# A change to a kernel

A Trainium2 kernel in raw Bass. Each change is traced through the code before it is run; then its result is given, and at the end why.

## The inputs

From the reference program:

~~~python
kernel_name = 'mk_early_fusion_d1_tok_img768_r4_377022'
~~~

The reference program's inputs, by name, type and shape:

~~~text
x: float32 [32, 3, 64, 64]
txt: float32 [32, 32, 192]
L0_tok_gamma: float32 [3840]
L0_tok_beta: float32 [3840]
L0_tok_W: float32 [3840, 192]
L0_tok_b: float32 [192]
L0_attn_w_qkv: float32 [192, 576]
L0_attn_w_proj: float32 [192, 192]
L0_attn_b_proj: float32 [192]
L0_attn_temperature: float32 [12, 1, 1]
L0_ffn_b2: float32 [192]
L0_ffn_W1: int32 [768, 192]
L0_ffn_b1: int32 [768]
L0_ffn_W2: int32 [192, 768]
L0_ffn_gelu_lut: int32 [64]
~~~

## The kernel

This version passes the check below. Parts that the changes do not touch are left out, as marked.

~~~python
import struct
from contextlib import ExitStack
import concourse.bass as bass
from concourse import mybir
ALU = mybir.AluOpType
ACT = mybir.ActivationFunctionType
AX = mybir.AxisListType
F32 = mybir.dt.float32
BF16 = mybir.dt.bfloat16
I32 = mybir.dt.int32
ds = bass.ds
P = 128
NB = 32
NTOK = 48
NPATCH = 4
E = 192
EC = 96
C2 = E // EC
T = NTOK // 4
TT = NPATCH
NROW = NB * NTOK
PIX = 16
WIN = PIX + 2
CH = 3
ROWS = CH * WIN
NXM = 6
NA = WIN // NXM
KC = WIN * NXM
NCH = NA * CH
# ... lines 30 to 33 left out
PATCH_DIM = PIX * PIX * 15
SHIFTS = ((0, 0), (0, -1), (0, 1), (-1, 0), (1, 0))
NS = len(SHIFTS)
ORDER = (0, 1, 2, 3, 4)
ALL, FIRST, REST = range(6), range(3), range(3, 6)
SP_WEIGHTS = ((0, ALL), (2, ALL), (3, REST), (4, ALL))
ACT_WEIGHTS = ((1, ALL), (3, FIRST))
HEADS = 12
D = 16
PAIRS = HEADS // 2
KPAD = 64
SCALE = D ** -0.5
NI = NB // 2
EPS = 1e-5
F = 768
FC = F // P
SIGN = (1, 3, 5)
LUT = 64
GT = 4
NG = T // GT
NORM_ACT = 3
NGT = GT * P
MAGIC = 1.5 * 2.0 ** 23
S_IN = 0.02
M1 = 0.02 * 0.01 / 0.05
# ... lines 59 to 66 stand in the diff
TEXT_AFTER = (0, 0, 0, 8)
TEXT_EARLY = 6
TOGETHER = ((0, 1), (2,), (3,))
BIAS_BETWEEN = ((4, 5, 6, 7), (8, 9), (10, 11))
Y_BANKS = (0, 1, 3, 7, 0, 1)
B_QT = 2
# ... lines 73 to 78 stand in the diff
def exists(i):
    return 0 <= i < NI
def placement(s, xm):
    oy, ox = SHIFTS[s]
    a0 = 0 if xm - 1 - ox >= 0 else 1
    x0 = NXM * a0 + xm - 1 - ox
    return x0, a0, (PIX - 1 - x0) // NXM + 1, NXM * (1 + oy) + xm
def bits(value):
    return struct.unpack("<I", struct.pack("<f", value))[0] >> 16
def two_counts(first, second):
    return struct.unpack("<f", struct.pack("<I", bits(second) << 16 | bits(first)))[0]
def build(nc, x, txt, gamma, beta, w_tok, b_tok, w_qkv, w_proj, b_proj, temp, b2, w1, b1, w2, lut, out):
    with ExitStack() as ctx:
        def sb(name, shape, dt=F32):
            return ctx.enter_context(nc.sbuf_tensor(name, shape, dt))
        def sem(name):
            return ctx.enter_context(nc.semaphore(name))
        ps = ctx.enter_context(nc.psum_tensor("ps", [P, 8, 512], F32))
        psb = ps[:, :, :].bitcast(BF16)
        ident = sb("ident", [P, P])
        identb = sb("identb", [P, P], BF16)
        ones = sb("ones", [P, P])
        onesb = sb("onesb", [P, 2, P], BF16)
        zcol = sb("zcol", [P, ROWS])
        place = sb("place", [WIN, NPL])
# ... lines 104 to 114 left out
        warm = sb("warm", [P, 1])
# ... lines 116 to 136 left out
        var1 = sb("var1", [P, T])
        less_mean = sb("less_mean", [P, T])
        text_off = sb("text_off", [P, T])
        rstd = sb("rstd", [P, T])
        hnt_mem = sb("hnt_mem", [P, C2 * NB * KPAD])
        hnt = hnt_mem[0:EC, :].rearrange("p (c n) -> p c n", c=C2)
        wqkv = sb("wqkv", [EC, C2, 3 * E])
        wp = sb("wp", [EC, C2, E])
        bp = sb("bp", [P, E])
        q_ab = sb("q_ab", [P, 2, 4 * NTOK + KPAD - NTOK])
        q_c = sb("q_c", [P, 2, 2 * NTOK + KPAD - NTOK])
        vb = sb("vb", [P, 2, 2, 2, PAIRS, 2, D])
# ... lines 149 to 151 left out
        pt = wa_mem[:, 0:at_sm].rearrange("p (b j m k) -> p b j m k", b=2, j=PAIRS, m=2)
# ... lines 153 to 156 left out
        pr = xs_mem[:, 0:4 * HEADS * KPAD].rearrange("p (b n k) -> p b n k", b=4, n=HEADS)
        rs = sb("rs", [P, 2, HEADS])
        aot = xc_mem[0:EC, 0:C2 * NROW].rearrange("p (c n) -> p c n", c=C2)
# ... lines 160 to 172 left out
        b1i = sb("b1i", [P, FC], I32)
        b1f = sb("b1f", [P, FC])
        tfast = sb("tfast", [P, FC])
        afast = sb("afast", [P, FC])
        tall = sb("tall", [P, FC, LUT])
        w1i = sb("w1i", [P, FC, E], I32)
        w1b = sb("w1b", [P, FC, E], BF16)
        w1t = sb("w1t", [EC, C2, FC, P], BF16)
        w2i = sb("w2i", [EC, C2, F], I32)
        w2b = sb("w2b", [EC, C2, F], BF16)
        w2t = sb("w2t", [P, FC, E], BF16)
# ... lines 184 to 196 left out
        qt = sb("qt", [EC, 2, C2, NGT], BF16)
        g = xs_mem[:, 0:FC * NGT].bitcast(BF16).rearrange("p (b n k) -> p b n k", b=2, n=FC)
# ... lines 199 to 209 left out
        dmask_ready = sem("dmask_ready")
        exp_table = sem("exp_table")
        sqrt_table = sem("sqrt_table")
# ... lines 213 to 250 left out
        q_ready = sem("q_ready")
        k_ready = sem("k_ready")
        v_ready = sem("v_ready")
        scores_ps = sem("scores_ps")
        masked = sem("masked")
# ... lines 256 to 262 left out
        pt_ready = sem("pt_ready")
        o_ps = sem("o_ps")
        aot_ready = sem("aot_ready")
# ... lines 266 to 268 left out
        wsum_bank = sem("wsum_bank")
# ... lines 270 to 297 left out
        def window(t):
            at = PIX * t - 1
            parts = {0: ((1, NXM - 1), (NXM, WIN - NXM)), TT - 1: ((0, WIN - NXM), (WIN - NXM, NXM - 1))}.get(t, ((0, WIN),))
            return [(d0, n, xs_rows[:, :, at + d0:at + d0 + n]) for d0, n in parts]
# ... lines 302 to 314 left out
        hnt_tok = hnt[:, :, :].rearrange("p c (b n) -> p c b n", n=KPAD)[:, :, :, 0:NTOK].rearrange(
# ... lines 316 to 328 left out
        def place_weights(eng, s, parts):
            eng.wait_ge(wa_zero[s], 1)
            for xm in parts:
                x0, a0, na, at = placement(s, xm)
                eng.dma_start(wa[at:at + NXM * (PIX - 1) + 1:NXM, s, CH * a0:CH * (a0 + na), :].rearrange("p (a c) e -> p a (c e)", c=CH),
                              w_rows[:, x0:PIX:NXM, s * CH:s * CH + CH, :].rearrange("y x c e -> y x (c e)")).then_inc(w_in[s], 16)
        def hnt_copy(act, t, n):
            act.wait_ge(hnt_ps, n + 1)
            nc.scalar.copy(hnt_tok[:, :, t], ps[0:EC, n % 3, 0:2 * P].rearrange("p (c b q) -> p c b q", c=2, q=4)).then_inc(hnt_ready, 1)
# ... lines 338 to 344 left out
        def normalize(t):
            nc.vector.tensor_scalar(hn[:, t], h[:, t], mv[:, t, 0:1], rstd[:, t:t + 1],
                                    ALU.subtract, ALU.mult).then_inc(hn_ready, 1)
        def turn(pe, t, n):
# ... lines 349 to 354 left out
            for c in range(C2):
                last = nc.tensor.transpose(ps[0:EC, n % 3, c * P:(c + 1) * P], hn[:, t, c * EC:(c + 1) * EC], ident[:, :])
            last.then_inc(hnt_ps, 1)
        block = ctx.enter_context(nc.Block())
        @block.sync
        def _(sp):
# ... lines 361 to 366 left out
            for a, b, at in ((0, E, 0), (E + P, 2 * E, E), (E, E + P, 2 * P), (2 * E, 3 * E, 2 * E)):
                sp.dma_start(wqkv[:, :, at:at + b - a],
                             w_qkv.rearrange("(c p) n -> p c n", p=EC)[:, :, a:b]).then_inc(wqkv_in, 16)
            sp.dma_start(tempb[:, :], temp.rearrange("h a b -> (a b h)").partition_broadcast(P)).then_inc(temp_in, 16)
            sp.dma_start(bp[:, :], b_proj.partition_broadcast(P)).then_inc(bp_in, 16)
            sp.dma_start(wp[:, :, :], w_proj.rearrange("(c p) n -> p c n", p=EC)).then_inc(wp_in, 16)
            sp.dma_start(lutb[:, :], lut.partition_broadcast(P)).then_inc(lut_in, 16)
            sp.dma_start(b1i[:, :], b1.rearrange("(p i) -> p i", i=FC)).then_inc(b1_in, 16)
            sp.dma_start(w1i[:, :, :], w1.rearrange("(p i) e -> p i e", i=FC)).then_inc(w1_in, 16)
            sp.dma_start(b2b[:, :], b2.partition_broadcast(P)).then_inc(b2_in, 16)
            sp.dma_start(w2i[:, :, :], w2.rearrange("(c p) n -> p c n", p=EC)).then_inc(w2_in, 16)
# ... lines 378 to 387 left out
        def _(pool):
# ... lines 389 to 408 left out
            gp.memset(onesb[:, 1], 2.0)
            gp.memset(onesb[:, 0], 1.0).then_inc(consts_ready, 1)
# ... lines 411 to 414 left out
            then(gp.affine_select(out=eye[:, :], in_=eye[:, :], compare_op=ALU.not_equal, fill=1.0,
                                  base=-KPAD, pattern=[[-1, NTOK]], channel_multiplier=1))
            gp.memset(q_ab[:, :, 4 * NTOK:], 0.0)
            gp.memset(q_c[:, :, 2 * NTOK:], 0.0).then_inc(pads_zero, 1)
            gp.iota(kidx[:, :], pattern=[[1, LUT]], base=0, channel_multiplier=0).then_inc(pads_zero, 1)
            gp.memset(vb[:, :, :, :, :, :, :], 0.0).then_inc(pads_zero, 1)
            gp.memset(hnt[:, :, :].rearrange("p c (b n) -> p c b n", n=KPAD)[:, :, :, NTOK:KPAD], 0.0).then_inc(pads_zero, 1)
            pool.wait_ge(gbp_ready, 1)
            for n, s in enumerate(ORDER):
                pool.wait_ge(w_in[s], 16 * 6)
                scale = gbp[:, 0, s, 0:CP].unsqueeze(2).broadcast_to([KC, CP, E])
                if n == 0:
                    gp.tensor_tensor(we[:, 0:CP], wa[:, s, 0:CP], scale, ALU.mult).then_inc(folded, 1)
                else:
                    if n >= 2:
                        pool.wait_ge(folded, n)
                    gp.tensor_tensor(scaled[:, :, :], wa[:, s, 0:CP], scale, ALU.mult).then_inc(scaled_ready, 1)
                    pool.wait_ge(scaled_ready, n)
                    pool.wait_ge(folded, n)
                    gp.tensor_tensor(we[:, 0:CP], we[:, 0:CP], scaled[:, :, :], ALU.add).then_inc(folded, 1)
            pool.wait_ge(temp_in, 16)
            then(gp.tensor_tensor(dheads[:, :], eye[:, :].unsqueeze(1).broadcast_to([P, HEADS, NTOK]),
                                  tempb[:, :].unsqueeze(2).broadcast_to([P, HEADS, NTOK]), ALU.mult))
            then(gp.tensor_scalar(dheads[:, :], dheads[:, :], -1.0, 1.0, ALU.mult, ALU.add))
# ... lines 439 to 447 stand in the diff
            def add_bias(t):
                if t >= TT:
                    pool.wait_ge(text_ready, t - TT + 1)
                else:
                    pool.wait_ge(hn_ready, t + 1)
                gp.tensor_tensor(h[:, t], h[:, t], bp[:, :], ALU.add).then_inc(h_bias, 1)
            pool.wait_ge(bp_in, 16)
            pool.wait_ge(var_ready, 1)
            gp.tensor_tensor(rstd_t[:, :], var_t[:, :], mhalf[:, 0:TT], ALU.pow).then_inc(rstd_ready, 1)
            pool.wait_ge(lnv_ready, 1)
            gp.tensor_tensor(rstd[:, TT:T], var1[:, TT:T], mhalf[:, 0:T - TT], ALU.pow).then_inc(text_scaled, 1)
            pool.wait_ge(text_scaled, 1)
            pool.wait_ge(text_mean, 1)
            gp.tensor_tensor(text_off[:, TT:T], less_mean[:, TT:T], rstd[:, TT:T], ALU.mult).then_inc(text_scaled, 1)
            for n, tiles in enumerate(TOGETHER):
                lo, hi = tiles[0], tiles[-1] + 1
                pool.wait_ge(lnv_ready, n + 2)
                gp.tensor_tensor(rstd[:, lo:hi], var1[:, lo:hi], mhalf[:, 0:hi - lo], ALU.pow).then_inc(lns_ready, 1)
                for t in BIAS_BETWEEN[n]:
                    add_bias(t)
            def shift(i, buf):
                pool.wait_ge(max_ready, i + 1)
                gp.tensor_tensor(sm[:, buf], sm[:, buf],
                                 mx[:, buf].unsqueeze(2).broadcast_to([P, HEADS, NTOK]),
                                 ALU.subtract).then_inc(shifted, 1)
            def divide(i, buf):
                pool.wait_ge(rs_ready, i + 1)
# ... lines 475 to 489 stand in the diff
                for t in range(GT * gi, GT * gi + GT):
                    gp.tensor_tensor(h[:, t], h[:, t], cb[:, :], ALU.add).then_inc(h2_bias, 1)
                pool.wait_ge(h2_bias, GT * (gi + 1))
            def add_residual(gi):
                for k in range(2):
                    pool.wait_ge(yo_scaled, 2 * gi + k + 1)
                    r = slice(GT * gi + 2 * k, GT * gi + 2 * k + 2)
                    gp.tensor_tensor(yo[:, r], yo[:, r], h[:, r], ALU.add).then_inc(y_ready, 1)
            add_constant(0)
            add_constant(1)
            add_constant(2)
            add_residual(0)
            add_residual(1)
            pool.wait_ge(y_last, 2)
            pool.wait_ge(y_ready, 4)
            pool.dma_start(out_txt[:, 3], yo[3:P:4, TT:T, :]).then_inc(out_pool, 16)
            pool.wait_ge(out_pool, 16)
        @block.scalar
        def _(act):
            a = nc.scalar
            act.dma_start(gb[:, 0], gamma.rearrange("(y k) -> y k", y=PIX)).then_inc(gb_in, 16)
            act.dma_start(gb[:, 1], beta.rearrange("(y k) -> y k", y=PIX)).then_inc(gb_in, 16)
            load_rows(act, 2)
            load_rows(act, 3)
# ... lines 514 to 516 left out
            a.activation(warm[:, :], zcol[:, 0:1], ACT.Exp).then_inc(exp_table, 1)
# ... lines 518 to 557 left out
            for t in range(TT, T):
                a.activation(hn[:, t], h[:, t], ACT.Identity, bias=text_off[:, t:t + 1], scale=rstd[:, t:t + 1]).then_inc(text_ready, 1)
            for n in range(T):
                hnt_copy(act, n + TT if n < T - TT else n - (T - TT), n)
            def w_copy(u):
                act.wait_ge(wt_ps, u + 1)
                bank = WT_BANKS[u % 2]
                if u < 2:
                    a.copy(w1t[:, :, 3 * u:3 * u + 3, :].rearrange("p c n k -> p n c k"),
                           psb[0:EC, bank, 0:6 * P].rearrange("p (n c k) -> p n c k", n=3, c=C2)).then_inc(wt_ready, 1)
                else:
                    a.mul(w2t[:, u % 2:FC:2, :], psb[:, bank, 0:3 * E].rearrange("p (n e) -> p n e", n=3),
                          0.5 if u % 2 in SIGN else 1.0).then_inc(wt_ready, 1)
            def q_copy(i):
                gp = i // 2 % 2
                act.wait_ge(proj_ps, i + 2)
                if later(i, 4):
                    act.wait_ge(scores_ps, i - 2)
                a.mul(q_ab[:, gp, 0:4 * NTOK], ps[:, B_QA, 0:4 * NTOK], SCALE).then_inc(q_ready, 1)
                a.mul(q_c[:, gp, 0:2 * NTOK], ps[:, B_QA, AT_C:AT_C + 2 * NTOK], SCALE).then_inc(q_ready, 1)
            def v_copy(i):
                act.wait_ge(pv_ps, i + 2)
                if later(i, 4):
                    act.wait_ge(o_ps, i - 2)
                for eo in range(2):
                    rows = slice(KPAD * eo, KPAD * eo + KPAD)
                    a.copy(vb[rows, i // 2 % 2, :, :, :, eo, 0:D].rearrange("p b m j d -> p (b m j) d"),
                           ps[rows, B_QA:B_QB + 1, AT_V:AT_V + E].rearrange("p b (n d) -> p b n d", d=D)).then_inc(v_ready, 1)
            def exp(i, buf):
                act.wait_ge(shifted, i + 1)
                if later(i, 4):
                    act.wait_ge(pt_ps, 2 * (i - 3))
                a.activation(pr[:, i % 4, :, 0:NTOK], sm[:, buf], ACT.Exp).then_inc(probs_ready, 1)
            def pt_copy(i, buf):
                if later(i, 2):
                    act.wait_ge(o_ps, i - 1)
                for n, (bank, pairs) in enumerate(((B_PT + 1, slice(4, PAIRS)), (B_PT, slice(0, 4)))):
                    act.wait_ge(pt_ps, 2 * i + n + 1)
                    count = pairs.stop - pairs.start
# ... lines 597 to 603 stand in the diff
            act.wait_ge(pads_zero, 5)
# ... lines 605 to 635 stand in the diff
                a.sqrt(rstd[:, GT * gi:GT * gi + GT], rstd[:, GT * gi:GT * gi + GT]).then_inc(ln2s, 1)
            def ln2_norm(gi):
                act.wait_ge(rq_ready, 2 * (gi + 1))
                if gi >= 2:
                    act.wait_ge(qb_ready, gi - 1)
                for k in range(NORM_ACT):
                    t = GT * gi + k
                    a.activation(qn[:, gi % 2, k], h[:, t], ACT.Identity, bias=bq[:, t:t + 1],
                                 scale=rq[:, t:t + 1]).then_inc(qn_ready, 1)
            def qt_copy(gi):
                act.wait_ge(qt_ps, gi + 1)
                if gi >= 2:
                    act.wait_ge(f1_ps, FC * (gi - 1))
                a.copy(qt[:, gi % 2], psb[0:EC, B_QT, :].rearrange("p (c k) -> p c k", c=2)).then_inc(qt_ready, 1)
            def signs(gi, chunks=SIGN):
                for n in chunks:
                    job = FC * gi + n
                    act.wait_ge(f1_ps, job + 1)
                    if gi >= 2:
                        act.wait_ge(f2_ps, 2 * (gi - 1))
                    with act.If(n_steps < 2):
                        a.activation(g[:, gi % 2, n, :], ps[:, HID_BANKS[job % len(HID_BANKS)], :], ACT.Sign,
                                     bias=afast[:, n:n + 1]).then_inc(g_act, 1)
            def scale_out(gi):
# ... lines 660 to 670 left out
            signs(0, SIGN[:2])
            qt_copy(1)
            ln2_norm(2)
            signs(0, SIGN[2:])
# ... lines 675 to 680 left out
        def _(dve):
# ... lines 682 to 693 left out
            for rows, low, high, middle in ((slice(2, WIN - 2), 1.0, 4.0, 5.0), (slice(1, WIN - 1, PIX - 1), 1.0, 3.0, 4.0),
# ... lines 695 to 697 left out
                last = count[:, :, rows, WIN // 2 - 1:WIN // 2]
                if low:
                    v.memset(last, two_counts(high, low)).then_inc(count_ready, 1)
                else:
                    v.memset(last.bitcast(I32), bits(high)).then_inc(count_ready, 1)
            dve.wait_ge(gbw_zero, 1)
            for s, (oy, ox) in enumerate(SHIFTS):
                dve.wait_ge(gb_ps, ROW_SHIFTS.index(oy) + 1)
                v.tensor_copy(gbw[:, :, s, 1 + ox:1 + ox + PIX, :],
                              gb_bank(ROW_SHIFTS.index(oy))[:, :, :, s * CH:s * CH + CH]).then_inc(gbw_ready, 1)
# ... lines 708 to 755 left out
            v.tensor_scalar(var1[:, TT:T], mv[:, TT:T, 1], EPS, None, ALU.add).then_inc(lnv_ready, 1)
            def steps_of_table(part):
# ... lines 758 to 779 left out
                if part == 3:
                    then(v.tensor_scalar(tfast[:, :], b1f[:, :], -1.0, lcol[:, 1:2], ALU.mult, ALU.add))
                    v.tensor_scalar(afast[:, :], tfast[:, :], -1.0, 0.5, ALU.mult, ALU.add)
                    v.tensor_tensor(tall[:, :, :], thr[:, :].unsqueeze(1).broadcast_to([P, FC, LUT]),
                                    b1f[:, :].unsqueeze(2).broadcast_to([P, FC, LUT]), ALU.subtract)
# ... lines 785 to 792 left out
                    then(v.tensor_scalar(cbf[:, :], cbf[:, :], S_OUT, None, ALU.mult))
            dve.wait_ge(brow_ready, 1)
            dve.wait_ge(rstd_ready, 1)
            for n, tiles in enumerate(TOGETHER):
                lo, hi = tiles[0], tiles[-1] + 1
                for t in tiles:
                    dve.wait_ge(tok_ps, t + 1)
                    v.scalar_tensor_tensor(h[:, t], ps[:, 4 + t, 0:E], rstd_t[:, t:t + 1], brow[:, :],
                                           ALU.mult, ALU.add).then_inc(h_ready, 1)
                dve.wait_ge(h_ready, hi)
                layernorm_stats(tiles, then)
                v.tensor_scalar(var1[:, lo:hi], mv[:, lo:hi, 1], EPS, None, ALU.add).then_inc(lnv_ready, 1)
                steps_of_table(n)
                dve.wait_ge(lns_ready, n + 1)
                for t in tiles:
                    normalize(t)
            steps_of_table(3)
            steps_of_table(4)
            dve.wait_ge(dmask_ready, 6)
            def own_keys(i):
                dve.wait_ge(proj_ps, i + 2)
                if later(i, 4):
                    dve.wait_ge(scores_ps, i - 2)
                for keys, at, n in ((ks_ab[:, i // 2 % 2].rearrange("p b m n k -> p (b m) n k"), 0, 4), (ks_c[:, i // 2 % 2], AT_C, 2)):
# ... lines 817 to 827 stand in the diff
                dve.wait_ge(masked, i + 1)
                v.tensor_reduce(mx[:, buf], sm[:, buf], AX.X, ALU.max).then_inc(max_ready, 1)
            def row_sum(i, buf):
                dve.wait_ge(probs_ready, i + 1)
                if later(i, 2):
                    dve.wait_ge(divided, i - 1)
                v.tensor_reduce(rs[:, buf], pr[:, i % 4, :, 0:NTOK], AX.X, ALU.add).then_inc(summed, 1)
                dve.wait_ge(summed, i + 1)
# ... lines 836 to 853 stand in the diff
            n_steps = dve.value_load(steps_i[0:1, 0:1], min_val=0, max_val=LUT)
            dve.wait_ge(h_bias, T)
            def residual(u):
                r = slice(2 * u, 2 * u + 2)
                dve.wait_ge(y_ps, u + 1)
                v.tensor_tensor(h[:, r], h[:, r], ps[:, Y_BANKS[u], 0:2 * E].rearrange("p (t e) -> p t e", t=2),
                                ALU.add).then_inc(h2_ready, 1)
                dve.wait_ge(h2_ready, u + 1)
                for t in range(2 * u, 2 * u + 2):
                    v.bn_stats(stats[:, t, :], h[:, t]).then_inc(stats_ready, 1)
            def variances(gi):
                r = slice(GT * gi, GT * gi + GT)
                dve.wait_ge(stats_ready, GT * (gi + 1))
                for t in range(GT * gi, GT * gi + GT):
                    ins = v.bn_aggr(mv[:, t, :], stats[:, t, :])
                then(ins)
                v.tensor_scalar(rstd[:, r], mv[:, r, 1], EPS, None, ALU.add).then_inc(ln2v, 1)
            def factors(gi):
                r = slice(GT * gi, GT * gi + GT)
                dve.wait_ge(ln2s, gi + 1)
                then(v.reciprocal(rq[:, r], rstd[:, r]))
                then(v.tensor_scalar(rq[:, r], rq[:, r], 1.0 / S_IN, None, ALU.mult))
                v.scalar_tensor_tensor(bq[:, r], mv[:, r, 0], -1.0, rq[:, r], ALU.mult, ALU.mult).then_inc(rq_ready, 2)
                dve.wait_ge(rq_ready, 2 * (gi + 1))
# ... lines 878 to 889 left out
            def steps_of(gi, chunks=range(FC)):
                for n in chunks:
                    job = FC * gi + n
                    mine = n not in SIGN
                    done = g_dve if mine else g_act
                    same = [k for k in range(FC) if (k in SIGN) == (n in SIGN)]
                    count_of = len(same) * gi + same.index(n)
# ... lines 897 to 949 left out
        def _(pe):
            mm = nc.tensor.matmul
            tr = nc.tensor.transpose
            def keep_clock(n, bank):
                for _ in range(n):
                    mm(ps[:, bank, 0:P], ones[:, :], ones[:, :], start=True, stop=True)
            pe.wait_ge(ones_ready, 1)
            keep_clock(4, 0)
            pe.wait_ge(ident_ready, 1)
            pe.wait_ge(gb_in, 32)
            for n, oy in enumerate(ROW_SHIFTS):
                mm(ps[0:WIN, 4 + n, 0:2 * PIX * 15], row_shift[:, 1 - oy:1 - oy + WIN], gb[:, :, :].rearrange("p k j -> p (k j)"),
# ... lines 962 to 964 left out
            for xm in range(NXM):
                last = mm(ps[0:KC, 3, 0:2 * NS * NCH].rearrange("p (k a c) -> p k a c", a=NA, c=CH),
# ... lines 967 to 969 left out
            last.then_inc(gbp_ps, 1)
            keep_clock(16, 0)
            def turn_windows(t):
                pe.wait_ge(centred[t], 3)
                for c0 in range(0, NCH, 3):
# ... lines 975 to 977 left out
                    for k in range(3):
                        last = tr(ps[0:KC, j % 2, k * P:(k + 1) * P], xc[:, t, (c0 + k) * KC:(c0 + k + 1) * KC], ident[:, :])
                    last.then_inc(xt_ps, 1)
            def bias_row(n, s):
                pe.wait_ge(w_in[s], 16 * 6)
                for ch in range(NCH):
                    j = (n * NCH + ch) % 4
                    last = mm(ps[32 * j:32 * j + 32, 3, 0:E], gbp[:, 1, s, ch:ch + 1].broadcast_to([KC, 32]), wa[:, s, ch],
                              start=(n == 0 and ch < 4), stop=(n == NS - 1 and ch >= NCH - 4),
                              tile_position=(0, 32 * j), skip_group_check=True)
                if n == NS - 1:
                    last.then_inc(bpart_ps, 1)
# ... lines 990 to 995 left out
            def turn_weights(u):
                if u >= 2:
                    pe.wait_ge(wt_ready, u - 1)
                bank = WT_BANKS[u % 2]
                for k in range(3):
                    for c in range(C2):
                        if u < 2:
                            last = tr(psb[0:EC, bank, (2 * k + c) * P:(2 * k + c + 1) * P], w1b[:, 3 * u + k, c * EC:(c + 1) * EC], identb[:, :])
                        else:
                            last = tr(psb[:, bank, k * E + c * EC:k * E + (c + 1) * EC], w2b[:, c, 2 * k + u % 2:F:FC], identb[0:EC, 0:EC])
                last.then_inc(wt_ps, 1)
            def tokens(t):
                for ch in range(NCH):
                    last = mm(ps[:, 4 + t, 0:E], xt[:, t, ch], we[:, ch], start=(ch == 0), stop=(ch == NCH - 1))
                last.then_inc(tok_ps, 1)
            pe.wait_ge(xt_act, TT * 3)
            pe.wait_ge(folded, NS)
            pe.wait_ge(we_ready, NCH - CP)
            turned = 0
            for t in range(TT):
                tokens(t)
                for n in range(turned, turned + TEXT_AFTER[t]):
                    turn(pe, n + TT, n)
                turned += TEXT_AFTER[t]
                if t == 0:
                    pe.wait_ge(bpart_ready, 1)
                    pe.wait_ge(btok_in, 16)
                    mm(ps[:, 3, 0:E], ones[:, :], bpart[:, :], start=True, stop=False)
                    mm(ps[:, 3, 0:E], ones[0:1, :], btok[:, :], start=False, stop=True).then_inc(brow_ps, 1)
            pe.wait_ge(brow_ready, 1)
            for t in range(TT):
                turn(pe, t, T - TT + t)
                keep_clock((0, 0, 2, 4)[t], 3)
            pe.wait_ge(wqkv_in, 16 * 4)
            pe.wait_ge(hnt_ready, T)
            pe.wait_ge(pads_zero, 5)
            def images(c, i, n):
                return hnt[:, c, i * 2 * KPAD:i * 2 * KPAD + n * KPAD].rearrange("p (m k) -> p m k", m=n)[:, :, 0:NTOK]
            def project(i):
                if later(i, 2):
                    pe.wait_ge(q_ready, i)
# ... lines 1037 to 1050 stand in the diff
                pe.wait_ge(k_ready, min(i + 4, NI))
                if later(i, 2):
                    pe.wait_ge(v_ready, i)
                for b in range(2):
                    for m in range(2):
                        for c in range(C2):
                            for eo in range(2):
                                image = 2 * (i + b) + m
                                last = mm(ps[KPAD * eo:KPAD * eo + KPAD, B_QA + b, AT_V + m * EC:AT_V + (m + 1) * EC],
                                          hnt[:, c, image * KPAD:(image + 1) * KPAD],
# ... lines 1061 to 1076 stand in the diff
                                q, k = q_ab[rows, gp, (2 * buf + m) * NTOK:(2 * buf + m) * NTOK + KPAD], ks_ab[rows, gp, buf, m]
                            else:
# ... lines 1079 to 1091 stand in the diff
                    if j == 5:
# ... lines 1093 to 1108 stand in the diff
            project(0)
            pe.wait_ge(w_cast, 2)
            pe.wait_ge(dve_consts, 2)
            pe.wait_ge(h_ready, TT)
# ... lines 1113 to 1149 stand in the diff
            pe.wait_ge(wp_in, 16)
            def out_proj(u):
                if Y_BANKS[u] in Y_BANKS[:u]:
                    pe.wait_ge(h2_ready, Y_BANKS.index(Y_BANKS[u]) + 1)
                for t in range(2):
                    tile = 2 * u + t
                    for c in range(C2):
                        last = mm(ps[:, Y_BANKS[u], t * E:(t + 1) * E], aot[:, c, tile * P:(tile + 1) * P], wp[:, c],
                                  start=(c == 0), stop=(c == 1))
                last.then_inc(y_ps, 1)
            def turn_q(gi):
                pe.wait_ge(qb_ready, gi + 1)
                if gi >= 1:
                    pe.wait_ge(qt_ready, gi)
                for c in range(C2):
                    for k in range(GT):
                        last = tr(psb[0:EC, B_QT, (GT * c + k) * P:(GT * c + k + 1) * P],
                                  qb[:, gi % 2, k, c * EC:(c + 1) * EC], identb[:, :])
                last.then_inc(qt_ps, 1)
            def wait_steps(gi, n):
                mine = [k for k in range(FC) if (k in SIGN) == (n in SIGN)]
                pe.wait_ge(g_act if n in SIGN else g_dve, len(mine) * gi + mine.index(n) + 1)
            def ffn_in(gi, chunks=range(FC)):
                pe.wait_ge(qt_ready, gi + 1)
                for n in chunks:
                    job = FC * gi + n
                    if job >= len(HID_BANKS):
                        wait_steps(*divmod(job - len(HID_BANKS), FC))
                    elif HID_BANKS[job] in Y_BANKS:
                        pe.wait_ge(h2_ready, T // 2 - Y_BANKS[::-1].index(HID_BANKS[job]))
                    for c in range(C2):
                        last = mm(ps[:, HID_BANKS[job % len(HID_BANKS)], :], w1t[:, c, n], qt[:, gi % 2, c, :],
                                  start=(c == 0), stop=(c == 1))
                    last.then_inc(f1_ps, 1)
            def ffn_out(gi, halves=(0, 1)):
                pe.wait_ge(h2_ready, 4)
                pe.wait_ge(g_dve, (FC - len(SIGN)) * (gi + 1))
                pe.wait_ge(g_act, len(SIGN) * (gi + 1))
                for k in halves:
                    if gi >= 1:
                        pe.wait_ge(yo_scaled, 2 * (gi - 1) + k + 1)
                    for t in range(2):
                        for n in range(FC):
                            last = mm(ps[:, OUT_BANKS[k], t * E:(t + 1) * E], g[:, gi % 2, n, (2 * k + t) * P:(2 * k + t + 1) * P],
                                      w2t[:, n], start=(n == 0), stop=(n == FC - 1))
                    last.then_inc(f2_ps, 1)
            for u in range(T // 2 - 1):
                out_proj(u)
            keep_clock(8, HID_BANKS[0])
            turn_q(0)
            out_proj(T // 2 - 1)
            ffn_in(0, range(FC - 1))
            keep_clock(5, 3)
            turn_q(1)
            keep_clock(4, 3)
            ffn_in(0, (FC - 1,))
            ffn_in(1, range(FC - 1))
            keep_clock(6, 3)
            ffn_in(1, (FC - 1,))
# ... lines 1209 to 1232 left out
~~~

## The check

Each version is built for the chip and then run in the instruction-level simulator with its race detector on. The run must end, and the outputs must be finite and agree with the reference within bounds. A version can fail by a data race, a semaphore race, a deadlock, NaN or inf, wrong values, a read of memory that it has not written, or a refusal by the build. The simulator fills memory that was never written with NaN and refuses most reads of bytes that still belong to an earlier tile.

## Change 1, to the kernel above

~~~diff
--- before.py
+++ after.py
@@ -59,8 +59,9 @@
 S_OUT = 0.01 * 0.01
 LUT_SHIFT = 118
 ZP_G = 120.0
-PIECE_AT = ((4, 0, 2, 3, 5, 1), (2, 3, 0, 4, 1, 5))
-PIECE = 384
+PIECE_AT = ((0, 4, 2, 5, 1, 3), (0, 3, 1, 4, 2, 5))
+PIECE, FIRST_PIECE = 352, (0, 160)
+MASK_COPIES = (((0, 4), (2, 5), (1, 3)), ((0, 1), (2, 4), (3, 5)))
 def slot_of(head, buf):
     return PIECE_AT[buf][head // 2] * 2 + head % 2
 WT_BANKS = (6, 7)
@@ -73,6 +74,7 @@
 HID_BANKS = (4, 5, 6, 0, 1)
 OUT_BANKS = (3, 7)
 B_QA, B_QB, B_S, B_PT, B_O, B_SUM = 0, 1, 2, 6, 7, 2
+B_LAST = {NI - 3: 3, NI - 2: 4, NI - 1: 5}
 AT_C, AT_V, AT_O = 4 * NTOK, 6 * NTOK, 2 * P
 def later(i, n):
     return i >= n
@@ -439,9 +441,9 @@
             by_pair = dheads[:, :, :].rearrange("p (j e) k -> p j (e k)", e=2)
             for buf in range(2):
                 pieces = dmask[:, buf].rearrange("p (j e) k -> p j (e k)", e=2)
-                for at in range(0, PAIRS, 2):
-                    first, second = PIECE_AT[buf].index(at), PIECE_AT[buf].index(at + 1)
-                    gp.tensor_copy(pieces[:, at:at + 2], by_pair[:, first:second + 1:second - first]).then_inc(dmask_ready, 1)
+                for first, second in MASK_COPIES[buf]:
+                    to, then_to = PIECE_AT[buf][first], PIECE_AT[buf][second]
+                    gp.tensor_copy(pieces[:, to:then_to + 1:then_to - to], by_pair[:, first:second + 1:second - first]).then_inc(dmask_ready, 1)
             for t in range(TT):
                 pool.wait_ge(centred[t], 3)
             gp.memset(pr[:, :, :, NTOK:KPAD], 0.0).then_inc(pads_zero, 1)
@@ -475,15 +477,13 @@
                 gp.tensor_tensor(pr[:, i % 4, :, 0:NTOK], pr[:, i % 4, :, 0:NTOK],
                                  rs[:, buf].unsqueeze(2).broadcast_to([P, HEADS, NTOK]),
                                  ALU.mult).then_inc(divided, 1)
-            def step(i, buf):
-                if exists(i):
-                    shift(i, buf)
-                if exists(i - 1):
-                    divide(i - 1, 1 - buf)
             for t in range(TT):
                 add_bias(t)
-            for i in range(NI + 1):
-                step(i, i % 2)
+            for i in range(0, NI, 2):
+                shift(i, 0)
+                shift(i + 1, 1)
+                divide(i, 0)
+                divide(i + 1, 1)
             pool.wait_ge(cb_ready, 1)
             def add_constant(gi):
                 pool.wait_ge(qb_ready, min(gi + 2, NG))
@@ -597,7 +597,8 @@
                     a.copy(pt[:, buf, pairs], ps[:, bank, 0:count * P].rearrange("p (j m k) -> p j m k", j=count, m=2)[:, :, :, 0:NTOK]).then_inc(pt_ready, 1)
             def aot_copy(i):
                 act.wait_ge(o_ps, i + 1)
-                o = ps[0:EC, B_O, AT_O:AT_O + C2 * 2 * NTOK].rearrange("p (c m k) -> p c m k", c=2, m=2)
+                bank, at = (B_LAST[i], 0) if i in B_LAST else (B_O, AT_O)
+                o = ps[0:EC, bank, at:at + C2 * 2 * NTOK].rearrange("p (c m k) -> p c m k", c=2, m=2)
                 for c in range(C2):
                     a.copy(aot_img[:, c, :, 2 * i:2 * i + 2, :].rearrange("p t m q -> p m t q"),
                            o[:, c].rearrange("p m (t q) -> p m t q", q=4)).then_inc(aot_ready, 1)
@@ -605,31 +606,37 @@
             q_copy(0)
             w_copy(0)
             w_copy(1)
-            q_copy(2)
-            def step(i, buf):
-                if exists(i - 2):
-                    pt_copy(i - 2, buf)
-                if exists(i):
-                    exp(i, buf)
+            def steps(i):
                 if exists(i - 3):
-                    aot_copy(i - 3)
-                if buf == 0 and exists(i):
-                    v_copy(i)
-                if buf == 1 and exists(i + 3):
-                    q_copy(i + 3)
+                    pt_copy(i - 3, 1)
+                if exists(i - 4):
+                    aot_copy(i - 4)
+                if exists(i + 2):
+                    q_copy(i + 2)
                 if i == 0:
                     w_copy(2)
                     w_copy(3)
-            for i in range(NI):
-                step(i, i % 2)
+                if exists(i - 2):
+                    pt_copy(i - 2, 0)
+                exp(i, 0)
+                if exists(i - 3):
+                    aot_copy(i - 3)
+                exp(i + 1, 1)
+                if exists(i - 2):
+                    v_copy(i - 2)
+            for i in range(0, NI, 2):
+                steps(i)
+            pt_copy(NI - 3, 1)
+            v_copy(NI - 2)
+            aot_copy(NI - 4)
+            pt_copy(NI - 2, 0)
+            aot_copy(NI - 3)
+            pt_copy(NI - 1, 1)
+            aot_copy(NI - 2)
+            aot_copy(NI - 1)
             act.wait_ge(wsum_bank, 1)
             a.copy(wsum[:, :], ps[:, B_SUM, 0:E]).then_inc(wsum_ps, 1)
             a.sqrt(warm[:, :], rstd[:, 0:1]).then_inc(sqrt_table, 1)
-            pt_copy(NI - 2, 0)
-            aot_copy(NI - 3)
-            aot_copy(NI - 2)
-            pt_copy(NI - 1, 1)
-            aot_copy(NI - 1)
             n_steps = act.value_load(steps_i[0:1, 0:1], min_val=0, max_val=LUT)
             def ln2_std(gi):
                 act.wait_ge(ln2v, gi + 1)
@@ -817,11 +824,11 @@
                     v.tensor_tensor(keys, ps[:, B_QB, at:at + n * NTOK].rearrange("p (m k) -> p m k", m=n).unsqueeze(2).broadcast_to([P, n, 2, NTOK]),
                                     own_head[:, :].unsqueeze(1).unsqueeze(3).broadcast_to([P, n, 2, NTOK]), ALU.mult).then_inc(k_ready, 1)
             def mask(i, buf):
-                dve.wait_ge(scores_ps, i + 1)
+                dve.wait_ge(scores_ps, i + 2 - buf)
                 if later(i, 2):
                     dve.wait_ge(probs_ready, i - 1)
                 v.tensor_tensor(sm[:, buf].rearrange("p (j e) k -> p j (e k)", e=2),
-                                ps[:, B_S:B_S + 5, :].rearrange("p b k -> p (b k)")[:, 0:PAIRS * PIECE].rearrange(
+                                ps[:, B_S:B_S + 5, :].rearrange("p b k -> p (b k)")[:, FIRST_PIECE[buf]:FIRST_PIECE[buf] + PAIRS * PIECE].rearrange(
                                     "p (j k) -> p j k", j=PAIRS)[:, :, 0:2 * NTOK],
                                 dmask[:, buf].rearrange("p (j e) k -> p j (e k)", e=2), ALU.mult).then_inc(masked, 1)
             def row_max(i, buf):
@@ -836,18 +843,14 @@
                 v.reciprocal(rs[:, buf], rs[:, buf]).then_inc(rs_ready, 1)
             dve.wait_ge(dve_consts, 2)
             own_keys(0)
-            mask(0, 0)
-            row_max(0, 0)
-            own_keys(2)
-            def step(i, buf):
-                if exists(i + 1):
-                    mask(i + 1, 1 - buf)
-                    row_max(i + 1, 1 - buf)
-                row_sum(i, buf)
-                if buf == 1 and exists(i + 3):
-                    own_keys(i + 3)
-            for i in range(NI):
-                step(i, i % 2)
+            for i in range(0, NI, 2):
+                for buf in range(2):
+                    mask(i + buf, buf)
+                    row_max(i + buf, buf)
+                if exists(i + 2):
+                    own_keys(i + 2)
+                row_sum(i, 0)
+                row_sum(i + 1, 1)
             dve.wait_ge(wsum_ps, 1)
             dve.wait_ge(b2_in, 16)
             v.scalar_tensor_tensor(cb[:, :], wsum[:, :], cbf[:, 0:1], b2b[:, :], ALU.mult, ALU.add).then_inc(cb_ready, 1)
@@ -1037,14 +1040,14 @@
                     pe.wait_ge(k_ready, i)
                 if later(i, 4):
                     pe.wait_ge(v_ready, i - 2)
-                for bank, at in ((B_QA, 0), (B_QB, 2 * P)):
-                    for c in range(C2):
-                        mm(ps[:, bank, 0:4 * NTOK], wqkv[:, c, at:at + P], images(c, i, 4), start=(c == 0), stop=(c == 1))
                 for bank, at in ((B_QA, P), (B_QB, P + KPAD)):
                     for c in range(C2):
                         for b in range(2):
-                            last = mm(ps[KPAD * b:KPAD * b + KPAD, bank, AT_C:AT_C + 2 * NTOK], wqkv[:, c, at:at + KPAD], images(c, i + b, 2),
-                                      start=(c == 0), stop=(c == 1), tile_position=(0, KPAD * b))
+                            mm(ps[KPAD * b:KPAD * b + KPAD, bank, AT_C:AT_C + 2 * NTOK], wqkv[:, c, at:at + KPAD], images(c, i + b, 2),
+                               start=(c == 0), stop=(c == 1), tile_position=(0, KPAD * b))
+                for bank, at in ((B_QA, 0), (B_QB, 2 * P)):
+                    for c in range(C2):
+                        last = mm(ps[:, bank, 0:4 * NTOK], wqkv[:, c, at:at + P], images(c, i, 4), start=(c == 0), stop=(c == 1))
                 last.then_inc(proj_ps, 2)
             def project_values(i):
                 pe.wait_ge(q_ready, min(i + 4, NI))
@@ -1061,16 +1064,16 @@
                                           wqkv[:, c, 2 * E:3 * E].rearrange("p (j e d) -> p e j d", e=2, d=D)[:, eo],
                                           start=(c == 0), stop=(c == 1), tile_position=(0, KPAD * eo))
                 last.then_inc(pv_ps, 2)
-            def scores(i, buf):
+            def scores(i):
                 gp = i // 2 % 2
-                pe.wait_ge(q_ready, i + 2 - buf)
-                pe.wait_ge(k_ready, i + 2 - buf)
-                if later(i, 1):
+                pe.wait_ge(q_ready, i + 2)
+                pe.wait_ge(k_ready, i + 2)
+                if later(i, 2):
                     pe.wait_ge(masked, i)
-                for pairs in (range(4), range(4, PAIRS)):
+                for lot in (((0, 0), (0, 1), (0, 2), (0, 3)), ((1, 0), (1, 1), (1, 2), (1, 3)), ((0, 4), (0, 5), (1, 4), (1, 5))):
                     for m in range(2):
-                        for j in pairs:
-                            at = PIECE * PIECE_AT[buf][j]
+                        for buf, j in lot:
+                            at = FIRST_PIECE[buf] + PIECE * PIECE_AT[buf][j]
                             row = 32 * (j if j < 4 else 2 * buf + j - 4)
                             rows = slice(row, row + 32)
                             if j < 4:
@@ -1079,13 +1082,13 @@
                                 q, k = q_c[rows, gp, m * NTOK:m * NTOK + KPAD], ks_c[rows, gp, m]
                             last = mm(ps[KPAD * m:KPAD * m + KPAD, B_S + at // 512, at % 512:at % 512 + 2 * NTOK], q,
                                       k.rearrange("p n k -> p (n k)"), start=True, stop=True, tile_position=(row, KPAD * m))
-                last.then_inc(scores_ps, 1)
+                last.then_inc(scores_ps, 2)
             def turn_probs(i, buf):
                 pe.wait_ge(divided, i + 1)
                 if later(i, 1):
                     pe.wait_ge(pt_ready, 2 * i)
                 if later(i, 2):
-                    pe.wait_ge(aot_ready, 2 * (min(i + 1, NI) - 2) if i < NI - 1 else 2 * (NI - 1))
+                    pe.wait_ge(aot_ready, 2 * (min(i, NI - 2) - 1))
                 for j in (4, 5, 0, 1, 2, 3):
                     last = tr(ps[:, B_PT + j // 4, (j % 4) * P:(j % 4) * P + P],
                               pr[:, i % 4, slot_of(2 * j, buf):slot_of(2 * j, buf) + 2, :].rearrange("p e k -> p (e k)"), ident[:, :])
@@ -1093,16 +1096,17 @@
                         last.then_inc(pt_ps, 1)
                 last.then_inc(pt_ps, 1)
             def values(i, buf):
-                pe.wait_ge(pt_ready, 2 * (i + 1) + (1 if exists(i + 2) else 0))
+                pe.wait_ge(pt_ready, 2 * (i + 1) + (1 if i not in B_LAST else 0))
                 pe.wait_ge(v_ready, i + 2 - buf)
-                if later(i, 1):
+                if later(i, 1) and i not in B_LAST:
                     pe.wait_ge(aot_ready, 2 * i)
+                bank, at_o = (B_LAST[i], 0) if i in B_LAST else (B_O, AT_O)
                 for c in range(C2):
                     for m in range(2):
                         for k in range(3):
                             j = 3 * c + k
-                            at = AT_O + (2 * c + m) * NTOK
-                            last = mm(ps[32 * k:32 * k + 32, B_O, at:at + NTOK],
+                            at = at_o + (2 * c + m) * NTOK
+                            last = mm(ps[32 * k:32 * k + 32, bank, at:at + NTOK],
                                       vb[:, i // 2 % 2, buf, m, j].rearrange("p e d -> p (e d)"), pt[:, buf, j, m],
                                       start=True, stop=True, tile_position=(0, 32 * k))
                 last.then_inc(o_ps, 1)
@@ -1113,37 +1117,39 @@
             turn_weights(0)
             turn_weights(1)
             keep_clock(2, 4)
-            scores(0, 0)
-            project(2)
-            def step(i, buf):
-                if exists(i + 1):
-                    scores(i + 1, 1 - buf)
-                if exists(i - 3):
-                    values(i - 3, 1 - buf)
-                if buf == 0:
-                    project_values(i)
+            def steps(i):
+                scores(i)
+                if exists(i - 4):
+                    values(i - 4, 0)
+                if exists(i + 2):
+                    project(i + 2)
                 if i == 0:
                     turn_weights(2)
                     turn_weights(3)
-                if i == 1:
+                if i == 2:
                     pe.wait_ge(wt_ready, 4)
-                if buf == 1 and exists(i + 3):
-                    project(i + 3)
-                if i == NI - 1:
-                    pe.wait_ge(masked, NI)
-                    for n in range(FC):
-                        last = mm(ps[:, B_SUM, 0:E], onesb[:, 1 if n in SIGN else 0], w2t[:, n], start=(n == 0), stop=(n == FC - 1))
-                    last.then_inc(wsum_bank, 1)
-                if exists(i - 1):
-                    turn_probs(i - 1, 1 - buf)
-            for i in range(NI):
-                step(i, i % 2)
+                if exists(i - 2):
+                    turn_probs(i - 2, 0)
+                if exists(i - 3):
+                    values(i - 3, 1)
+                if exists(i - 2):
+                    project_values(i - 2)
+                    turn_probs(i - 1, 1)
+            for i in range(0, NI, 2):
+                steps(i)
+            project_values(NI - 2)
+            values(NI - 4, 0)
+            pe.wait_ge(masked, NI)
+            for n in range(FC):
+                last = mm(ps[:, B_SUM, 0:E], onesb[:, 1 if n in SIGN else 0], w2t[:, n], start=(n == 0), stop=(n == FC - 1))
+            last.then_inc(wsum_bank, 1)
+            keep_clock(2, B_QA)
+            turn_probs(NI - 2, 0)
             values(NI - 3, 1)
             keep_clock(2, B_QA)
+            turn_probs(NI - 1, 1)
             values(NI - 2, 0)
-            keep_clock(2, B_QA)
-            turn_probs(NI - 1, 1)
-            keep_clock(2, B_QA)
+            keep_clock(4, B_QA)
             values(NI - 1, 1)
             keep_clock(4, B_QA)
             pe.wait_ge(aot_ready, 2 * NI)
~~~

### Trace

1. Hunks in order.
- Constants: PIECE_AT permuted, PIECE 384 to 352, FIRST_PIECE, MASK_COPIES, B_LAST = {13: 3, 14: 4, 15: 5}.
- Pool: mask copies into dmask; shift/divide regrouped in pairs of images.
- ACT: aot_copy bank choice; new `steps(i)` over even i and a new tail (pt_copy, v_copy, aot_copy).
- DVE: mask waits `scores_ps, i + 2 - buf` and reads from FIRST_PIECE; paired loop.
- PE: project's order of matmuls; `scores(i)` for both bufs, scores_ps += 2; the aot_ready wait in turn_probs; values' bank and waits; new `steps(i)` and tail.

2. Do score pieces overlap or straddle banks? Buf 0 starts at 0, 352, 704, 1056, 1408, 1760; buf 1 at 160, 512, 864, 1216, 1568, 1920; each is 96 wide.
- Relative bank 0: 0-95, 160-255, 352-447.
- Bank 1: 0-95, 192-287, 352-447.
- Bank 2: 32-127, 192-287, 384-479.
- Bank 3: 32-127, 224-319, 384-479.

No overlap and no straddle, so banks 2 to 5 serve. The mask slice ends at 160 + 2112 = 2272, below 2560.

3. Are the mask copies right? Buf 0 has (0,4) to pieces 0 and 1, (2,5) to 2 and 5, (1,3) to 4 and 5. By PIECE_AT[0] = (0,4,2,5,1,3), pair 0 is at 0, pair 4 at 1, pair 2 at 2, pair 5 at 3, pair 1 at 4, pair 3 at 5. So (2,5) goes to 2 and 3, correcting the line above. Buf 1 has (0,1) to 0 and 3, (2,4) to 1 and 2, (3,5) to 4 and 5. Every piece is written once. There are six increments, which `dve.wait_ge(dmask_ready, 6)` expects.

4. Scores and masks. `scores(i)` adds 2, so mask(0,0) waits for 2 and mask(1,1) also waits for 1+2-1 = 2. scores(2) waits `masked` 2. Neither side can run past the other, and no mask reads a bank that PE is still filling.

5. First PE trips. Before the loop project(0) runs, then turn_weights(0) and (1). steps(0):
- scores(0) needs q_ready 2 and k_ready 2, given by q_copy(0) and own_keys(0).
- project(2) needs q_ready 2 and k_ready 2; `later(2, 4)` is false.
- turn_weights(2) and (3) follow.
- exists(-2) is false, so turn_probs and project_values are skipped.

After steps(0), no project_values has been issued and pv_ps is 0. The old loop called `project_values(i)` at `buf == 0`, so project_values(0) ran in its step 0.

6. ACT steps(0): q_copy(2) waits proj_ps 4, met by project(2), and q_ready becomes 4. w_copy(2) and (3), exp(0) and exp(1) follow through Pool's shifts. `if exists(i - 2): v_copy(i - 2)` is skipped. v_ready is 0. DVE's own_keys(2) waits proj_ps 4 and k_ready becomes 4.

7. PE steps(2): scores(2) needs q_ready 4, k_ready 4 and masked 2, all reachable. values(-2) is skipped. Then comes `if exists(i + 2): project(i + 2)`, that is project(4). Its waits are q_ready 4, k_ready 4, and `if later(i, 4): pe.wait_ge(v_ready, i - 2)`, that is v_ready >= 2. Who gives that value?

8. v_ready is incremented by the copies in `v_copy`, one per `eo`, two per call. v_copy(0) is now called in ACT's steps(2), and begins with `act.wait_ge(pv_ps, i + 2)`, that is pv_ps >= 2. pv_ps gets its 2 from `last.then_inc(pv_ps, 2)` at the end of project_values(0). In the new order project_values(0) is issued in PE's steps(2), under the second `if exists(i - 2):`, several lines after project(4). PE's instruction stream is in order and its wait on v_ready stands before project_values(0). The chain is project(4) waits for v_copy(0), v_copy(0) waits for project_values(0), and project_values(0) stands behind project(4) on the same stream. That is a cycle.

9. Can another increment open it? None of the printed lines outside v_copy raises v_ready, and none outside project_values raises pv_ps. The pre-loop lines are in view and hold no project_values. The wait is not in project_values: the hunk's context places it in `project`, ahead of `def project_values(i)`. Can ACT reach v_copy(0) earlier? In ACT's steps(2), q_copy(4) stands before it and waits proj_ps 6, which project(4) itself must give, so ACT stops there also. In the old order project(4) came in step 1, after project_values(0) of step 0, and ACT's v_copy(0) came in step 0; the reordering removed that.

10. Does the Trainium skill allow PE to reach past the wait? It says that TensorE may pull LDWEIGHTS ahead of in-flight MATMULs, while MATMULs stay in program order. project_values therefore cannot overtake project(4), and the hold does not depend on timing.

11. The rest, briefly. turn_probs(i) waits aot_ready 2(i-1), which covers the last values issued into bank 7. B_LAST banks 3, 4 and 5 are written after `masked, NI`, so no mask read meets them.

In the tail, the first `keep_clock(2, B_QA)` writes bank 0 after values(12,0), whose waits (pt_ready 27, v_ready 14, aot_ready 24) and `masked, NI` do not cover v_copy(14)'s reads of bank 0. The skill warns that accesses to one bank by two engines collide even at disjoint columns.

Likewise project_values(i-2), now issued after project(i+2), waits q_ready i+2 only, so q_copy(i+2) could still be reading bank 0. Both lie past project(4), so neither is reached.

12. Weighing: the cycle at project(4) holds on every schedule and comes in the second trip, before either bank conflict. PE is expected to stop at v_ready >= 2, with ACT at proj_ps >= 6 and DVE and Pool starved behind them. The forecast is a deadlock.

Verdict before the run: it deadlocks (chance of passing: 3 in 100).

### Result

The version deadlocked.

~~~text
DeadlockException: Deadlock detected!
simulate(): machine quiescent with 52 timeline(s) still parked — deadlock:
  core 0 I-1004: parked on SemWait { wait: SyncWait { sync_type: semaphore, id: 171, ant_name: Some("proj_ps"), wait_mode: sem_ge_imm, wait_value: Some(6), wait_reg: None }, receive_overhead_ns: 11 }
  core 0 I-2241: parked on SemWait { wait: SyncWait { sync_type: semaphore, id: 175, ant_name: Some("v_ready"), wait_mode: sem_ge_imm, wait_value: Some(2), wait_reg: None }, receive_overhead_ns: 29 }
  core 0 I-241: parked on SemWait { wait: SyncWait { sync_type: semaphore, id: 182, ant_name: Some("rs_ready"), wait_mode: sem_ge_imm, wait_value: Some(3), wait_reg: None }, receive_overhead_ns: 35 }
[cut]
~~~

## Trying a fix

Steps 8 and 9 found it: I-2241 is PE's `v_ready` 2 wait in `project(4)`, I-1004 is DVE's `proj_ps` 6 wait in `own_keys(4)`. The threshold must name the last value copy already fed. Step 11's two uncovered bank reads have the same cause and are mended too.

~~~diff
--- before.py
+++ after.py
@@ -1039,6 +1039,6 @@
                     pe.wait_ge(q_ready, i)
                     pe.wait_ge(k_ready, i)
-                if later(i, 4):
-                    pe.wait_ge(v_ready, i - 2)
+                if later(i, 6):
+                    pe.wait_ge(v_ready, i - 4)
                 for bank, at in ((B_QA, P), (B_QB, P + KPAD)):
                     for c in range(C2):
@@ -1051,6 +1051,6 @@
                 last.then_inc(proj_ps, 2)
             def project_values(i):
-                pe.wait_ge(q_ready, min(i + 4, NI))
-                pe.wait_ge(k_ready, min(i + 4, NI))
+                pe.wait_ge(q_ready, min(i + 6, NI))
+                pe.wait_ge(k_ready, min(i + 6, NI))
                 if later(i, 2):
                     pe.wait_ge(v_ready, i)
@@ -1144,4 +1144,5 @@
                 last = mm(ps[:, B_SUM, 0:E], onesb[:, 1 if n in SIGN else 0], w2t[:, n], start=(n == 0), stop=(n == FC - 1))
             last.then_inc(wsum_bank, 1)
+            pe.wait_ge(v_ready, NI)
             keep_clock(2, B_QA)
             turn_probs(NI - 2, 0)
~~~

`project(j)` now follows `project_values(j - 6)`, whose copy brings `v_ready` to j - 4. `project_values(p)` follows `project(p + 4)`, so both readers must reach p + 6; `q_copy` and `own_keys` stand early enough to give it. `v_ready` 16 comes from `v_copy(14)` before ACT needs any tail work of PE beyond `project_values(14)`. The stricter waits could close another cycle, but the recount finds none. A race in banks 3 to 7 remains the main risk. Chance of passing: 85 in 100.

The patched version failed with a data race.

~~~text
RaceCondition: Single-core race (core 0)
WRITE(rstd) without proper synchronization with prior op READ(rstd) which is Activation instruction #180, but this WRITE is only synchronized with Activation instructions through #179.
Prior Instruction I-672 : ACT Activation out=[dt.float32@warm_set:[[1, 128], [1, 1]]] in=[dt.float32@rstd_set:[[12, 128], [1, 1]], 0, 1, 0] func=ActivationFunctionType.Sqrt  update:S[sqrt_table]++1
Current Instruction I-1186 : DVE TensorScalarPtr wait:S[dve_step]>=30 out=[dt.float32@rstd_set:[[12, 128], [1, 4]]] in=[dt.float32@mv_set+1:[[24, 128], [2, 4]], 0.00001] op0=AluOpType.add reverse0=False op1=AluOpType.bypass reverse1=False apply_transpose=False is_tensor_scalar_addr=False is_scalar_tensor_tensor=False is_tensor_tensor_scan=False negate_second_output=False  update:S[ln2v]++1
~~~

### A second try, on top of the first

The deadlock is gone, and a race that it hid now shows. I-672 is ACT's `a.sqrt(warm[:, :], rstd[:, 0:1])`, Activation instruction 180. I-1186 is the write of `rstd[:, r]` in `variances(0)`, four columns from column 0. DVE's latest word from ACT is the `wsum` copy: DVE waits `wsum_ps` 1, which covers instructions through 179, and the square root comes just after it. Before change 1 the last pt and aot copies followed both, and `out_proj` waits for those, so `y_ps` likely carried the order. Change 1 moved the pair behind them. The repair can put the read before something that DVE already waits for. Placing the square root ahead of `act.wait_ge(wsum_bank, 1)` does so without another wait, and still loads the table after the last `exp`.

~~~diff
--- before.py
+++ after.py
@@ -635,7 +635,7 @@
             aot_copy(NI - 2)
             aot_copy(NI - 1)
+            a.sqrt(warm[:, :], rstd[:, 0:1]).then_inc(sqrt_table, 1)
             act.wait_ge(wsum_bank, 1)
             a.copy(wsum[:, :], ps[:, B_SUM, 0:E]).then_inc(wsum_ps, 1)
-            a.sqrt(warm[:, :], rstd[:, 0:1]).then_inc(sqrt_table, 1)
             n_steps = act.value_load(steps_i[0:1, 0:1], min_val=0, max_val=LUT)
             def ln2_std(gi):
~~~

ACT is a strict FIFO, so `wsum_ps` 1 now implies that the read of `rstd` has ended, and DVE waits for it before `variances(0)`. The square root needs no new producer, and `wsum_bank` is raised earlier on PE without any need of it, so no cycle arises. No count changes. What remains is a later race in the left-out tail that this message hid; the other printed readers of the tail are covered by `aot_ready` 32. Chance of passing: 88 in 100.

The patched version passed the check.

The run confirms that the deadlock and the `rstd` race are gone; the patched version was not run on a chip. The patch cures both. Its tail wait removes the overlap of the first tail `keep_clock` with `v_copy(14)`, which was the bank hazard itself; the bank edits were not tested alone. DVE could instead wait for `sqrt_table` 1, provided that no left-out line raises it earlier; this was not run. "have the same cause" fails for `keep_clock`: `v_copy(14)` moved behind `pt_copy(13, 1)`. "covered by `aot_ready` 32" fails for the `wsum` copy.

## Why change 1 failed

A wait must not depend, through any chain of engines, on work that stands behind it on its own in-order stream. `project` kept a threshold that held while `project_values(0)` ran in step 0 and `project(4)` in step 1; the new loop swaps them, so the copies to ask for are those of one trip earlier. The reverse pair needs the opposite shift, `min(i + 6, NI)`, since values of i now stand behind `project(i + 4)`.

The second fault follows another rule: a compute instruction's completion count covers that instruction and the compute instructions before it on a strict FIFO engine, not those behind it. `wsum_ps` therefore said nothing of the square root, and the later copies that once carried that order now came first.

A chip would hang on the first fault too: the waits are in the program, and each engine runs its own instruction stream.

The trace in hindsight. The forecast was right. Step 8 decided it, with step 9 excluding other increments; the message agrees.

Step 3 is false at "(2,5) to 2 and 5"; the true pieces are 2 and 3, and the step corrects this itself. Step 11's "2(i-1)" fails at i = 15, where `min(i, NI - 2)` makes the wait 26 and not 28; its conclusion stands, since the last values in bank 7 are those of i = 12.

Step 11's doubt about `q_copy(i+2)` holds only at i = 2. From i = 4 on, `values(i - 3, 1)` stands before `project_values(i - 2)` and waits for `pt_ready` 2i - 3, which the first copy of `pt_copy(i - 2, 0)` gives, and that copy follows `q_copy(i + 2)` on ACT. Step 11's bank doubts were not run: the patched version waits for `v_ready` 16 before the first tail `keep_clock` and raises the `project_values` waits to i+6. Step 9's claim of no other increment covers printed lines only.

The trace did not see the race on `rstd`, though ACT's new tail was listed in step 1: the square root now stood after the last copies, and nothing told DVE of its end before `variances(0)`. The run of the first patch, which got past the deadlock, brought it out.

To carry over. When a change moves a producer later on an in-order engine stream, check each wait kept in the calls that now stand ahead of it, and trace who raises that semaphore through the other engines back to the moved producer. When it moves a read later, check also which later signal of that engine had been telling the next writer that the read was over.
